# A change to a kernel

A Trainium2 kernel in raw Bass for eight cores. Each change is traced through the code before it is run; then its result is given, and at the end why.

## The inputs

From the reference program:

~~~python
kernel_name = 'mk_seq_postln_d1_jaxref_1024_9dcb24'
def setup_inputs(seed: int = 0):
    np.random.seed(seed)
    _w = jnp.asarray
    def _L0_attn_setup():
        import jax, jax.numpy as jnp
        import numpy as np
        B, S, D = (4, 2048, 1024)
        key = jax.random.key(seed)
        k1, k2 = jax.random.split(key)
        x = jax.random.normal(k1, (B, S, D), dtype=jnp.float32)
        W = jax.random.normal(k2, (2 * D, D), dtype=jnp.float32) * 0.02
        return {'x': x, 'W': W}
    _L0_attn_in = _L0_attn_setup()
    def _L0_ffn_setup():
        import jax, jax.numpy as jnp
        import numpy as np
        DIM = 1024
        def _reference_tuple_inner(x, W_r, W_k, W_v, mu_r, mu_k):
            B, T, C = x.shape
            x_prev = jnp.concatenate([jnp.zeros((B, 1, C), x.dtype), x[:, :-1, :]], axis=1)
            xr = mu_r * x + (1.0 - mu_r) * x_prev
            xk = mu_k * x + (1.0 - mu_k) * x_prev
            r = jax.nn.sigmoid(jnp.einsum('btc,dc->btd', xr, W_r))
            k = jnp.einsum('btc,dc->btd', xk, W_k)
            k_act = jnp.square(jax.nn.relu(k))
            out = r * jnp.einsum('btc,dc->btd', k_act, W_v)
            new_state = x[:, -1, :]
            return (out, new_state)
        key = jax.random.key(seed)
        ks = jax.random.split(key, 6)
        B, T, C = (8, 2048, DIM)
        x = jax.random.normal(ks[0], (B, T, C), dtype=jnp.float32)
        s = 1.0 / np.sqrt(C)
        W_r = jax.random.uniform(ks[1], (C, C), jnp.float32, -s, s)
        W_k = jax.random.uniform(ks[2], (C, C), jnp.float32, -s, s)
        W_v = jax.random.uniform(ks[3], (C, C), jnp.float32, -s, s)
        mu_r = jax.random.uniform(ks[4], (C,), jnp.float32)
        mu_k = jax.random.uniform(ks[5], (C,), jnp.float32)
        return {'x': x, 'W_r': W_r, 'W_k': W_k, 'W_v': W_v, 'mu_r': mu_r, 'mu_k': mu_k}
    _L0_ffn_in = _L0_ffn_setup()
    _d = {
        "L0_attn_x": _L0_attn_in["x"],
        "L0_attn_W": _L0_attn_in["W"],
        "L0_ffn_W_r": _L0_ffn_in["W_r"],
        "L0_ffn_W_k": _L0_ffn_in["W_k"],
        "L0_ffn_W_v": _L0_ffn_in["W_v"],
        "L0_ffn_mu_r": _L0_ffn_in["mu_r"],
        "L0_ffn_mu_k": _L0_ffn_in["mu_k"],
    }
    _x0 = _d["L0_attn_x"]
    _d["L0_attn_x"] = jax.random.normal(jax.random.fold_in(jax.random.key(seed), 1), (8, 2048, 1024), dtype=_x0.dtype)
    del _x0
    return _d
~~~

## The kernel

This version passes the check below. Parts that the changes do not touch are left out, as marked.

~~~python
import contextlib
import itertools
import numpy as np
import concourse.bass as bass
import concourse.mybir as mybir
from concourse.bass_utils import run_bass_kernel_spmd
F32 = mybir.dt.float32
BF16 = mybir.dt.bfloat16
AF = mybir.ActivationFunctionType
ALU = mybir.AluOpType
AX = mybir.AxisListType
S, D = 2048, 1024
# ... lines 13 to 16 left out
KB = 1024
# ... lines 18 to 22 left out
POS = {q: p for p, q in enumerate(ORDER)}
def build_program():
    nc = bass.Bass("TRN2", target_bir_lowering=False)
    def din(name, shape):
        return nc.dram_tensor(name, shape, F32, kind="ExternalInput").ap()
# ... lines 28 to 33 left out
    y_d = nc.dram_tensor("y", [S, D], F32, kind="ExternalOutput").ap()
    x1_d = nc.dram_tensor("x1", [S, D], F32, kind="Internal").ap()
    x1t_d = nc.dram_tensor("x1t", [D, S + 128], F32, kind="Internal").ap()
    wc_d = nc.dram_tensor("wc", [3, 2, 7, 512, 512], BF16, kind="Internal").ap()
    ka_d = nc.dram_tensor("ka", [D, S], F32, kind="Internal").ap()
    r_d = nc.dram_tensor("r", [S, D], F32, kind="Internal").ap()
    q_d = nc.dram_tensor("q", [D, S], F32, kind="Internal").ap()
    s0_d = nc.dram_tensor("s0", [128, 8192], BF16, kind="Internal").ap()
    vs_d = nc.dram_tensor("vs", [2, 2, 128, 4096], BF16, kind="Internal").ap()
# ... lines 43 to 48 left out
    oA, oB, oC, oD, oE, oF, oG = 0, 32 * KB, 64 * KB, 96 * KB, 128 * KB, 160 * KB, 176 * KB
    oST = 192 * KB
    oX = oST + NST * STG_B + 16
    oM = oX + 4 * KB
    XT = [hilo("XT0", 8, 512, oA), hilo("XT1", 8, 512, oB), hilo("XT2", 8, 512, oC), hilo("XT3", 8, 512, oE)]
    V = [hilo("V0", 4, 1024, oA + 16 * KB), hilo("V1", 4, 1024, oB + 16 * KB),
         hilo("V2", 4, 1024, oC + 16 * KB), hilo("V3", 4, 1024, oF)]
    XQ = [hilo("XQ0", 8, 512, oE + 16 * KB), hilo("XQ1", 8, 512, oE),
          hilo("XQ2", 8, 512, oE + 16 * KB), hilo("XQ3", 8, 512, oG)]
    STA = at("STA", [128, NST * 516], F32, oST)
    STG = [STA[:, i * 516:i * 516 + 513] for i in range(NST)]
    FOUR = [STA.rearrange("p (s w) -> p s w", w=516)[:, 0:4, 0:512],
            at("STB", [128, 2048], F32, oB + 16 * KB).rearrange("p (s w) -> p s w", w=512)]
    XS1 = at("XS1", [128, 4096], F32, oE + 16 * KB).rearrange("p (s w) -> p s w", w=512)
    def slots(name, offs):
        return [at(f"{name}{m}", [128, 4096], BF16, o).rearrange("p (h c w) -> p h c w", h=2, w=512)
                for m, o in enumerate(offs)]
    WQ = [[at(f"WQ{i}{n}", [128, 1024], BF16, (oD + i * 4 * KB if i < 6 else oB + i * 4 * KB) + e * 2 * KB)
           for e, n in enumerate("HL")] for i in range(NCH)]
    def two(name, off):
        return at(name, [128, 8192], BF16, off).rearrange("p (m h c w) -> p m h c w", m=2, h=2, w=512)
    WY01, WY36, WY45 = two("WY01", oF), two("WY36", oE + 16 * KB), two("WY45", oC + 16 * KB)
    WY = [WY01[:, 0], WY01[:, 1], slots("WY2", [oD + 24 * KB])[0], WY36[:, 0], WY45[:, 0], WY45[:, 1], WY36[:, 1]]
    WKS = [at(f"WKS{n}", [128, 512], F32, (oC, oE)[n // 8] + n % 8 * 2 * KB) for n in range(16)]
    SBF = [at(f"SBF{e}", [128, 8192], BF16, o) for e, o in enumerate([oD, oG])]
    SB = [[tuple(b[:, p * 2048 + h * 1024:p * 2048 + (h + 1) * 1024].rearrange("p (m w) -> p m w", w=256)
                 for h in range(2)) for p in range(4)] for b in SBF]
    QSN = [at(f"QSN{i}", [128, 512], F32, oD + 16 * KB + i * 2 * KB) for i in range(3)]
    QOUT = [at(f"QOUT{i}", [128, 512], F32, o) for i, o in enumerate([oD + 22 * KB, oX, oX + 2 * KB])]
    QFIRST = [at(f"QFIRST{i}", [128, 512], F32, oE + i * 2 * KB) for i in range(8)]
    HL = [at(f"HL{i}", [128, 1024], BF16, oB + 24 * KB + i * 2 * KB).rearrange("p (h w) -> p h w", w=512)
          for i in range(4)]
    WS = [at(f"WS{i}", [128, 2048], F32, oG + i * 8 * KB).rearrange("p (s w) -> p s w", w=512) for i in range(2)]
    PROB = at("PROB", [128, 2048], F32, oD)
    PROBS = at("PROBS", [128, 512], F32, oD + 28 * KB)
    PH = [at(f"PH{i}", [128, 1024], BF16, o) for i, o in enumerate([oD + 24 * KB, oD + 26 * KB, oST + 4 * STG_B])]
    PT = [at(f"PT{i}", [128, 1024], BF16, o)
          for i, o in enumerate([oD + 8 * KB, oD + 10 * KB, oD + 30 * KB, oX, oX + 2 * KB])]
    Z = [at(f"Z{i}", [128, 1024], F32, oD + 12 * KB + i * 4 * KB) for i in range(2)]
    XTS = [at(f"XTS{i}", [128, 512], F32, oD + 20 * KB + i * 2 * KB) for i in range(2)]
    def several(name, n, w, off):
        return at(name, [128, n * w], BF16, off).rearrange("p (m w) -> p m w", w=w)
# ... lines 91 to 104 stand in the diff
    AC = [[(seven(f"AC{b}{p}H", 256, o), seven(f"AC{b}{p}L", 256, o + 3584)) for p, o in enumerate(offs)]
          for b, offs in enumerate([[oD + 24 * KB, oC + 8 * KB, oC + 15 * KB, oC + 22 * KB],
                                    [oE, oE + 7 * KB, oB + 8 * KB, oB + 15 * KB]])]
    TP = [at(f"TP{i}", [128, 1024], F32, o) for i, o in enumerate([oD + 4 * KB, oB, oB + 4 * KB, oD + 16 * KB])]
    SU = [at(f"SU{i}", [128, 1024], F32, o) for i, o in enumerate([oX, oD])]
    SN = [at(f"SN{i}", [128, 512], F32, o) for i, o in enumerate([oE + 14 * KB, oC + 29 * KB, oD + 4 * KB])]
    OUT = [at(f"OUT{i}", [128, 512], F32, o) for i, o in enumerate([oD + 6 * KB, oB + 22 * KB, oST + 4 * STG_B])]
    RR = [at(f"RR{i}", [128, 1024], F32, oA + o * KB) for i, o in enumerate([0, 4, 24, 28, 8, 12])]
    X1 = [at(f"X1_{i}", [128, 1024], F32, o)
          for i, o in enumerate([oA + 16 * KB, oA + 20 * KB, oB + 24 * KB, oB + 28 * KB, oD + 8 * KB, oD + 12 * KB])]
# ... lines 115 to 136 left out
    ZERO = at("ZERO", [128, 512], F32, oC + 24 * KB)
    PS = [nc.alloc_psum_tensor(f"ps{i}", [128, 512], F32).ap() for i in range(8)]
    stack = contextlib.ExitStack()
    def sem(name):
        return stack.enter_context(nc.semaphore(name))
    ld_c = sem("ld_c")
    ld_x0 = [sem(f"ld_x0{i}") for i in range(2)]
    ld_h = [sem(f"ld_h{i}") for i in range(2)]
    ld_f = [sem(f"ld_f{i}") for i in range(2)]
    ld_st = [sem(f"ld_st{i}") for i in range(NST)]
# ... lines 147 to 157 stand in the diff
    ld_pt = [sem(f"ld_pt{i}") for i in range(5)]
    st_o = [sem(f"st_o{i}") for i in range(3)]
    ld_r, ld_x1, st_y = ([sem(f"{n}{i}") for i in range(NROW)] for n in ("ld_r", "ld_x1", "st_y"))
    pe_p, pe_s, pe_t, pe_pv = sem("pe_p"), sem("pe_s"), sem("pe_t"), sem("pe_pv")
    pe_m = {m: sem(f"pe_m{m}") for m in range(1, 8)}
    pe_v = sem("pe_v")
    v_step, v_st, v_p, v_pt = sem("v_step"), sem("v_st"), sem("v_p"), sem("v_pt")
    v_negm, v_z, v_var, v_x1 = sem("v_negm"), sem("v_z"), sem("v_var"), sem("v_x1")
    v_wp, v_ts, v_w, v_mx, v_ac = sem("v_wp"), sem("v_ts"), sem("v_w"), sem("v_mx"), sem("v_ac")
    v_k, v_x, v_xs, v_sl = sem("v_k"), sem("v_x"), sem("v_xs"), sem("v_sl")
    vv = sem("vv")
    a_k, a_x, a_t, a_s, a_q, av_u1 = sem("a_k"), sem("a_x"), sem("a_t"), sem("a_s"), sem("a_q"), sem("av_u1")
    v_c = {k: sem(f"v_c{k}") for k in (11, 22, 21, 12)}
    v_u = {k: sem(f"v_u{k}") for k in (2, 3, 4)}
    v_last = sem("v_last")
    v_rm, v_y, v_init = sem("v_rm"), sem("v_y"), sem("v_init")
    a_st, a_p, a_pt, a_exp, a_xt = sem("a_st"), sem("a_p"), sem("a_pt"), sem("a_exp"), sem("a_xt")
    a_w, a_mx, a_ac, a_u1, a_y = sem("a_w"), sem("a_mx"), sem("a_ac"), sem("a_u1"), sem("a_y")
    a_re, a_ka, a_sig = sem("a_re"), sem("a_ka"), sem("a_sig")
    a_sm, a_nm, a_sq = sem("a_sm"), sem("a_nm"), sem("a_sq")
    g_rs, g_nb, g_s, g_add = sem("g_rs"), sem("g_nb"), sem("g_s"), sem("g_add")
    g_step = sem("g_step")
# ... lines 180 to 182 left out
    CH = []
    N = {}
    def add(name, items):
        N[name] = (len(CH), len(CH) + len(items))
# ... lines 187 to 191 left out
    def mixed(x):
        tt, p = 3 - x % 16 // 4, x % 4
        add(f"m{x}", [("m", x1t_d[c * 128:(c + 1) * 128, tt * 512 + 127:tt * 512 + 640], 2 * x + e)
                      for e, c in enumerate((p + 4, p))])
# ... lines 196 to 198 left out
    add("xq1a", [xs(q_d, 1, cc, XQ[1]) for cc in range(4)])
    add("xq1b", [xs(q_d, 1, cc, XQ[1]) for cc in range(4, 8)])
    for x in range(32):
        mixed(x)
    def ring_place(n):
        return n % NST if n < N["m0"][0] else (n - N["m0"][0]) % 4
    PLACE, NTH, OLD, last, times = [], [], [], {}, {}
    for n in range(len(CH)):
        i = ring_place(n)
        PLACE.append(i)
        OLD.append(last.get(i))
        last[i] = n
        times[i] = times.get(i, 0) + 1
        NTH.append(times[i])
    def landed(wait, n):
        wait(ld_st[PLACE[n]], 16 * NTH[n])
    n_plain = list(itertools.accumulate(1 if c[0] == "st" else 0 for c in CH))
    def plain(n):
# ... lines 217 to 232 stand in the diff
        return FOURS.index([f for f in FOURS if f[0:3] == (kind, a, half)][0])
    def four_landed(wait, n):
        wait(ld_f[FOURS[n][3]], 64 * NTH4[n])
    def pieces(k):
        kind, u = WU[k]
        if kind == "u" and u >= EARLY:
            return WS[u % 2]
        return FOUR[FOURS[four(kind, u)][3]]
    def x_at(t, p, kind="x"):
        if t == 1 and kind == "x":
            return XS1[:, p * 2:p * 2 + 2, :]
        n = four(kind, t, p // 2)
# ... lines 245 to 247 left out
    SORDER = [(0, "x"), (3, "x"), (2, "s"), (1, "s")]
    def s_unit(i):
        t, kind = SORDER[i // 4]
        return t, i % 4, kind
# ... lines 252 to 256 left out
    def plain_parts(k):
        kind, p = WU[k]
        if kind == "wv":
            return [((0, 2), WY01[:, :, 0, p, :], WY01[:, :, 1, p, :]),
                    ((2, 3), WY[2][:, 0, p, :], WY[2][:, 1, p, :])]
        h, l = UO_P[uo_at(p)]
        return [((0, 3), h, l)]
    def sums_parts(k):
        kind, p = WU[k]
        if kind == "wv":
            return [((0, 2), WY36[:, :, 0, p, :], WY36[:, :, 1, p, :]),
                    ((2, 4), WY45[:, :, 0, p, :], WY45[:, :, 1, p, :])]
        h, l = UO_T[uo_at(p)]
        return [((0, 4), h, l)]
    def span(src, ab):
        return src[:, ab[0], :] if ab[1] - ab[0] == 1 else src[:, ab[0]:ab[1], :]
    WPOS = (0, 1, 2, 3, 5, 6, 4)
# ... lines 274 to 314 left out
    def q_out(n):
        return QFIRST[n] if n < 8 else QOUT[1 + n % 2]
    def G(q):
        return q // 4 + 1
    def first(q):
        return sum(G(p) for p in ORDER[:POS[q]])
# ... lines 321 to 324 left out
    def after(q):
        return ORDER[POS[q] + 1] if POS[q] < 15 else None
# ... lines 327 to 340 left out
    def there(q, g):
# ... lines 342 to 344 left out
        while p is not None and (G(p) <= g or (p > 3) != (q > 3)):
# ... lines 346 to 348 left out
    for k in range(40):
        i = k % 5 if k < first(7) else k % 2
        j = k % 2 if k < first(7) else 2
        PTI.append(i)
        OLDPT.append(lastt.get(i))
        NPT.append(1 if OLDPT[k] is None else NPT[OLDPT[k]] + 1)
        PHI.append(j)
        OLDPH.append(lasth.get(j))
# ... lines 357 to 383 left out
        elif k in (6, 7, 5):
# ... lines 385 to 397 left out
    def pair_free(wait, x):
# ... lines 399 to 404 left out
        elif x >= 4:
            wait(pe_s, 40)
        elif x > 0:
            wait(v_ac, 2 * x)
        else:
            wait(v_pt, first(8) + 3)
    def sync_program(sy):
        def load_pieces(u):
            if u < EARLY + 2:
                sy.wait_ge(pe_s, first(12) + 4)
            else:
                sy.wait_ge(v_w, ku(u) - 1)
            for k, d in enumerate(unit_of(u)):
                sy.dma_start(out=WS[u % 2][:, k, :], in_=d).then_inc(ld_u[u % 2], 16)
        def load(n):
            if OLD[n] is not None:
# ... lines 421 to 425 left out
            elif PLACE[n] == 0:
                sy.wait_ge(v_w, ku(6) + 1)
            dst = STG[PLACE[n]] if CH[n][0] == "m" else STG[PLACE[n]][:, 0:512]
            sy.dma_start(out=dst, in_=CH[n][1]).then_inc(ld_st[PLACE[n]], 16)
        def loads(name, a=0, b=None):
            n0, n1 = N[name]
            for n in range(n0 + a, n1 if b is None else n0 + b):
# ... lines 433 to 438 left out
        def load_four(n):
            kind, i, half, q = FOURS[n]
            if n > 1:
                kind0, i0, half0, _ = FOURS[OLD4[n]]
                if kind0 == "x" and i0 == 2:
                    sy.wait_ge(v_x, x_done(i0, 2 * half0 + 1))
                elif kind0 in ("x", "s"):
                    sy.wait_ge(v_sl, s_done(i0, half0))
                else:
                    sy.wait_ge(v_w, WU.index((kind0, i0)) + 1)
            if kind in ("x", "s"):
                src = [x_rows(i, c) for p in (2 * half, 2 * half + 1) for c in (p, p + 4)]
            elif kind == "wv":
                src = quarters(wv_d, i)
            else:
                src = unit_of(i)
            for k, d in enumerate(src):
                sy.dma_start(out=FOUR[q][:, k, :], in_=d).then_inc(ld_f[q], 16)
        def load_v(t):
            for h in range(2):
                dst = V[t][h].rearrange("p c w -> p (c w)")
                sy.dma_start(out=dst, in_=vs_d[t - 2, h, :, :]).then_inc(ld_v[t - 2], 16)
        def load_half(s, m, h, done):
            src = wc_d[s, h, WPOS[m], :, :].rearrange("(c p) w -> p c w", p=128)
            sy.dma_start(out=W[s][m][:, h], in_=src).then_inc(done, 16)
        def load_slot(s, m, done):
            for h in range(2):
                load_half(s, m, h, done)
        def load_unit(x):
            if x < 32:
                for n in range(*N[f"m{x}"]):
# ... lines 470 to 474 left out
            for e, c in enumerate((p + 4, p)):
                sy.dma_start(out=tp(x)[:, e * 512:(e + 1) * 512],
                             in_=ka_d[c * 128:(c + 1) * 128, t0:t0 + 512]).then_inc(ld_t[tp_at(x) - 1], 16)
        def store_out(o):
            b, (i, j, u) = o // 8, QUARTERS[o % 8]
            t0 = tokens(2 * b) + i * 256
            if b < 4:
                sy.wait_ge(a_ka, o + 1)
                r0 = j * 512 + u * 256
                dst = ka_d[r0:r0 + 256, t0:t0 + 256].rearrange("(t p) s -> p t s", p=128)
                sy.dma_start(out=dst, in_=OUT[o % 3].rearrange("p (t s) -> p t s", s=256)).then_inc(st_o[o % 3], 16)
            else:
                sy.wait_ge(a_sig, o - 32 + 1)
                dst = r_d[t0 + u * 128:t0 + u * 128 + 128, j * 512:(j + 1) * 512]
                sy.dma_start(out=dst, in_=OUT[o % 3]).then_inc(st_o[o % 3], 16)
# ... lines 490 to 511 left out
        for i, cc in enumerate(CC):
            sy.dma_start(out=FOUR[i // 4][:, i % 4, :], in_=x_rows(0, cc)).then_inc(ld_x0[i] if i < 2 else ld_k[i + 1], 16)
            load_k(2 * i)
            load_k(2 * i + 1)
        for p in range(4):
            for e in range(2):
                sy.dma_start(out=XS1[:, 2 * p + e, :], in_=x_rows(1, p + 4 * e)).then_inc(ld_h[p // 2], 16)
        sy.dma_start(out=IDN, in_=ident_d).then_inc(ld_c, 16)
        sy.dma_start(out=MASK, in_=mask_d).then_inc(ld_c, 16)
        sy.dma_start(out=MUR, in_=mur_d).then_inc(ld_c, 16)
# ... lines 522 to 534 stand in the diff
            sy.wait_ge(st_v[i], 64)
        sy.wait_ge(pe_v, v_made(7, 7))
        load_v(2)
        sy.wait_ge(pe_v, v_made(7, 2))
        load_v(3)
        loads("xq0", 5)
        loads("xq2", 0, 5)
        def turn(q, g):
            k, w = first(q) + g, wid(q, g)
            sy.wait_ge(v_pt, k + 1)
            if OLDPT[k] is not None:
                sy.wait_ge(pe_pv, OLDPT[k] + 1)
            sy.dma_start_transpose(out=PT[PTI[k]][:, 0:2 * w].rearrange("p (c s) -> p c s", s=128),
                                   in_=PH[PHI[k]][:, 0:2 * w]).then_inc(ld_pt[PTI[k]], 16)
        for q in ORDER:
            for g in range(G(q)):
                turn(q, g)
            if q in UNIT_A and UNIT_A[q] + 2 < 12:
                load_pieces(UNIT_A[q] + 2)
# ... lines 554 to 565 stand in the diff
                    sy.wait_ge(st_xt[i], 16 * (POS[11] + 1))
                sy.wait_ge(st_zero, 32)
                load_unit(0)
                load_unit(1)
            elif q == 8:
                load_slot(0, 0, ld_w[0])
                load_slot(0, 4, ld_w[0])
            elif q == 7:
                load_unit(2)
# ... lines 575 to 582 stand in the diff
                    sy.wait_ge(st_xt[i], 16 * (POS[7] + 1))
                load_unit(4)
                load_slot(0, 3, ld_wm)
            elif q == LAST:
                load_slot(0, 6, ld_wg)
                load_slot(0, 2, ld_wg)
        for x in (5, 6, 7):
            load_unit(x)
        for b in range(12):
            s = b // 4
            for u in range(2):
# ... lines 594 to 603 left out
                def store(k):
                    store_out(8 * b + k)
                    if k in (0, 2, 3, 5, 6) and b % 4 < 3:
                        i = 5 * (b % 4) + (0, 2, 3, 5, 6).index(k)
                        if i == 0 and b == 0:
                            sy.wait_ge(pe_pv, 40)
                            sy.wait_ge(pe_s, 40)
# ... lines 611 to 651 left out
    def gpsimd_program(gp):
        done = [0]
        def step(ins):
            ins.then_inc(g_step, 1)
            done[0] += 1
            gp.wait_ge(g_step, done[0])
        def load_z(q):
            gp.dma_start(out=Z[POS[q] % 2], in_=xtok_d[q * 128:(q + 1) * 128, :]).then_inc(ld_z[POS[q] % 2], 16)
        def rstd(m):
            if 16 <= m < 31:
                gp.wait_ge(a_sq, m - 15)
                if m >= 18:
                    gp.wait_ge(a_y, m - 17)
                step(gp.tensor_scalar(VE[m % 2], SQ[m % 2], 1.0 / D, EPS, op0=ALU.mult, op1=ALU.add))
            else:
                gp.wait_ge(v_var, m + 1 if m < 16 else 17)
            gp.tensor_tensor(RS[m % 2], VE[m % 2], NEGH, op=ALU.pow).then_inc(g_rs, 1)
            if 16 <= m < 31:
                gp.wait_ge(g_rs, m + 1)
                gp.tensor_tensor(NB[m % 2], NM[m % 2], RS[m % 2], op=ALU.mult).then_inc(g_nb, 1)
        def sums(x):
            if x < 32:
                gp.wait_ge(v_mx, 2 * x + 2)
            else:
                keys_landed(gp.wait_ge, x)
            if x < 5:
                if x > 0:
                    gp.wait_ge(v_ac, 2 * x)
                else:
                    gp.wait_ge(pe_pv, max(k for k in range(first(7)) if PTI[k] > 2) + 1)
            elif x == 5:
                gp.wait_ge(v_pt, 40)
            else:
                gp.wait_ge(v_ac, 2 * (x - 1))
            a12, a22, a11, a21 = (tp(x)[:, k * 256:(k + 1) * 256] for k in range(4))
            s1, s2, s3, s4 = (su(x)[:, k * 256:(k + 1) * 256] for k in range(4))
            step(gp.tensor_tensor(s1, a21, a22, op=ALU.add))
            gp.tensor_tensor(s3, a11, a21, op=ALU.subtract)
            step(gp.tensor_tensor(s2, s1, a11, op=ALU.subtract))
            gp.tensor_tensor(s4, a12, s2, op=ALU.subtract).then_inc(g_s, 1)
        adds = [0]
        def residual(b, k):
            i, j, u = QUARTERS[k]
            g = 4 * (b - 8) + 2 * u + 1 - i
            c = slice(j * 512, (j + 1) * 512)
            gp.wait_ge(ld_x1[g % NROW], 16 * (g // NROW + 1))
            adds[0] += 1
            gp.wait_ge(v_rm, adds[0])
            gp.tensor_tensor(X1[g % NROW][:, c], X1[g % NROW][:, c], RR[g % NROW][:, c], op=ALU.add).then_inc(g_add, 1)
        def wc_at(u, h, a, b):
            p = u % 4
            return wc_d[u // 4, h, a:b, p * 128:(p + 1) * 128, :].rearrange("m p w -> p m w")
# ... lines 704 to 714 stand in the diff
            gp.dma_start(out=s0_d[:, c], in_=SBF[1][:, c]).then_inc(st_s0, 16)
        gp.wait_ge(v_init, 1)
        for i in range(2):
# ... lines 718 to 723 stand in the diff
            store_plain(u)
            store_sums(u)
        gp.wait_ge(pe_v, v_made(7, 3))
        load_z(ORDER[0])
        gp.wait_ge(v_p, 32)
        load_z(ORDER[1])
        for m, q in enumerate(ORDER):
            x = MIXES[after(q)] if after(q) in MIXES else None
# ... lines 732 to 735 left out
            gp.wait_ge(v_x1, m + 1)
            gp.dma_start(out=x1_d[q * 128:(q + 1) * 128, :], in_=Z[m % 2]).then_inc(st_x1[m % 2], 16)
            for i in range(2):
                gp.wait_ge(a_xt, 2 * m + i + 1)
                dst = x1t_d[i * 512:(i + 1) * 512, (q + 1) * 128:(q + 2) * 128].rearrange("(c p) s -> p c s", p=128)
                gp.dma_start(out=dst, in_=XTS[i].rearrange("p (c s) -> p c s", s=128)).then_inc(st_xt[i], 16)
            if m < 14:
                gp.wait_ge(st_x1[m % 2], 16 * (m // 2 + 1))
# ... lines 744 to 749 stand in the diff
            b, k, y = 8 + t // 2, 4 * (t % 2), 36 + 2 * t
            if y + 1 < 48:
                sums(y + 1)
            residual(b, k)
            if t > 0:
                rstd(2 * t + 14)
                rstd(2 * t + 15)
            residual(b, k + 1)
# ... lines 758 to 764 left out
    def tensor_program(te):
# ... lines 766 to 788 left out
        for i, cc in enumerate(CC):
# ... lines 790 to 799 left out
        for t in range(1, 4):
            x = XT[t]
            for j in range(8):
                te.wait_ge(a_q, 8 * (t - 1) + j + 1)
                for i, cc in enumerate(CC):
# ... lines 805 to 808 left out
        def product_v(v, k):
# ... lines 810 to 822 left out
            elif v == 0 and k == 6:
                te.wait_ge(v_w, WU.index(("wv", 3)) + 1)
# ... lines 825 to 839 left out
        def scores(blocks):
            for q, g in blocks:
                if (q, g) in ((15, 0), (11, 0), (7, 0), (3, 0)):
                    staged(N[{15: "xq3", 11: "xq2", 7: "xq1b", 3: "xq0"}[q]][1] - 1)
# ... lines 844 to 846 left out
                if p is not None:
                    te.wait_ge(a_exp, first(p) + g + 1)
# ... lines 849 to 855 left out
                mm.then_inc(pe_s, 1)
        def flip_x(q, i):
# ... lines 858 to 863 left out
            elif q == 3 and i == 0:
                te.wait_ge(a_exp, first(2) + 1)
            elif q == 14:
                te.wait_ge(a_exp, first(1 - i) + 1)
# ... lines 868 to 913 left out
        for q in ORDER:
# ... lines 915 to 934 left out
            for g in range(n):
# ... lines 936 to 943 left out
                turned(te.wait_ge, first(q) + g)
                pt = PT[PTI[first(q) + g]]
# ... lines 946 to 968 left out
    def vector_program(ve):
        done = [0]
        def step(ins):
            ins.then_inc(v_step, 1)
            done[0] += 1
            ve.wait_ge(v_step, done[0])
# ... lines 975 to 993 left out
        def t_sums(k):
# ... lines 995 to 999 left out
            done[0] += 2
            ve.wait_ge(v_step, done[0])
            step(ve.tensor_tensor(b22, b22, b11, op=ALU.subtract))
            ve.tensor_tensor(b21, b21, b22, op=ALU.subtract).then_inc(v_ts, 1)
        def low_sums(k):
# ... lines 1005 to 1007 left out
            ins.then_inc(v_w, 1)
# ... lines 1009 to 1015 left out
        def s_sums(i):
            t, p, kind = s_unit(i)
            x = x_at(t, p, kind)
            if kind == "x":
                ve.wait_ge(v_x, x_done(t, p))
            else:
                four_landed(ve.wait_ge, four(kind, t, p // 2))
            a11, a21, a12, a22 = x[:, 0, 0:256], x[:, 0, 256:512], x[:, 1, 0:256], x[:, 1, 256:512]
            ve.tensor_tensor(a22, a21, a22, op=ALU.add).then_inc(v_step, 1)
            ve.tensor_tensor(a21, a11, a21, op=ALU.subtract).then_inc(v_step, 1)
            done[0] += 2
            ve.wait_ge(v_step, done[0])
            step(ve.tensor_tensor(a11, a22, a11, op=ALU.subtract))
            ve.tensor_tensor(a12, a12, a11, op=ALU.subtract).then_inc(v_xs, 1)
        def low_s(i):
            hi, lo = s_into(i)
            ve.wait_ge(a_s, i + 1)
            minus(lo.rearrange("p (e m) w -> p e (m w)", e=2), hi.rearrange("p (e m) w -> p e (m w)", e=2),
                  x_at(*s_unit(i))).then_inc(v_sl, 1)
# ... lines 1035 to 1039 left out
            if v > 0:
                ve.wait_ge(vv, v_summed(v - 1, 12))
            add_v(QSN[1], QSN[0], vbank(v, 6), vv)
        def vu3(v):
            ve.wait_ge(pe_v, v_made(v, 7))
            ve.wait_ge(vv, v_summed(v, "u2"))
            add_v(QSN[2], QSN[1], vbank(v, 7), vv)
        def v_sum(v, c):
# ... lines 1048 to 1054 stand in the diff
            ve.wait_ge(vv, v_summed(v, "u3"))
            add_v(QOUT[o], QSN[1 if c == 12 else 2], vbank(v, k), vv)
        def low_v(v, c):
            m = 4 * v + TIMES_V.index(c)
            hi, lo = v_into(m)
            ve.wait_ge(a_p, m + 1)
            minus(lo, hi, vbank(v, 2) if c == 11 else QOUT[(22, 21, 12).index(c)]).then_inc(v_p, 1)
        ve.memset(ZERO, 0.0).then_inc(v_init, 1)
        ve.memset(NEGH, -0.5)
        ve.memset(CONST0.ap(), 0.0).then_inc(v_init, 1)
        for i in range(8):
# ... lines 1066 to 1068 left out
            if i in (4, 6):
                low_s(i // 2 - 2)
            if i in (2, 4, 6):
                s_sums(i // 2 - 1)
        def weights(k):
            low_plain(k)
            t_sums(k)
            low_sums(k)
        low_x(1, 0)
        low_x(1, 1)
        low_s(2)
        s_sums(3)
        low_x(1, 2)
        low_x(1, 3)
        low_s(3)
        for p in range(4):
            low_x(2, p)
        for k in range(3):
            weights(k)
        for half in range(2):
            low_x(3, 2 * half)
            low_x(3, 2 * half + 1)
            s_sums(4 + 2 * half)
# ... lines 1092 to 1129 stand in the diff
            if v == 6:
                low_st(*half_of("xq3", 4, 8))
            v_sum(v, 21)
            low_v(v, 21)
            v_sum(v, 12)
        low_v(7, 12)
        low_st(*N["xq0"])
        def row_max(q, g):
            w = wid(q, g)
            ve.wait_ge(pe_s, first(q) + g + 1)
# ... lines 1140 to 1145 left out
        def low_p_t(q, g):
            k, w = first(q) + g, wid(q, g)
# ... lines 1148 to 1150 left out
        def inv_sum(q):
            ve.wait_ge(a_exp, first(q) + G(q))
# ... lines 1153 to 1155 left out
        def variance(m, src, eps):
            for h in range(2):
                st = ve.bn_stats(BN[:, 6 * h:6 * h + 6], src[:, h * 512:(h + 1) * 512])
# ... lines 1159 to 1165 left out
        def attn_rows(q):
            m = POS[q]
            ve.wait_ge(ld_z[m % 2], 16 * (m // 2 + 1))
            ve.wait_ge(pe_pv, first(q) + G(q))
# ... lines 1170 to 1177 left out
        def mix(x):
            mu1 = MUK1 if x < 16 else MUR1
            for e, n in enumerate(range(*N[f"m{x}"])):
# ... lines 1181 to 1202 left out
        for q in ORDER:
            prev, nxt = before(q), after(q)
            early = nxt is not None and nxt not in ended(SCORES[q])
            if prev is not None:
# ... lines 1207 to 1209 left out
            for i, (c, g) in enumerate(SCORES[q]):
                row_max(c, g)
                if i == 0:
                    low_probs(q, 2, 4)
                    if prev is not None:
# ... lines 1215 to 1219 left out
                    if q in UNIT_A:
                        low_plain(ku(UNIT_A[q]))
                        t_sums(ku(UNIT_A[q]))
                if i == 1 and q in UNIT_A:
                    low_sums(ku(UNIT_A[q]))
# ... lines 1225 to 1232 left out
            if nxt is not None and not early:
                low_probs(nxt, 0, at_once(nxt))
            if q in CASTS:
                low_st(*CASTS[q])
            if q in MIXES:
                mix(MIXES[q])
            if nxt is not None:
# ... lines 1240 to 1340 left out
    def scalar_program(sc):
# ... lines 1342 to 1344 left out
                sc.copy(CH[n][2], STG[PLACE[n]][:, 0:512]).then_inc(a_st, 1)
        def flat(t, a, b):
            return t[:, a:b, :].rearrange("p m w -> p (m w)")
        def high_k(n):
            i, h = n // 2, n % 2
            sc.wait_ge(ld_k[k_sem(n)], 16 if n < 2 else 32 if n < 4 else 48)
            sc.copy(WQ[i][0][:, h * 512:(h + 1) * 512], WKS[n]).then_inc(a_k, 1)
# ... lines 1352 to 1357 stand in the diff
            if kind == "u" and u >= EARLY:
                sc.wait_ge(ld_u[u % 2], 64 * ((u - EARLY) // 2 + 1))
            else:
                four_landed(sc.wait_ge, four(kind, u))
            for ab, hi, lo in plain_parts(k):
                ins = sc.copy(hi, span(pieces(k), ab))
            ins.then_inc(a_w, 1)
        def high_t(k):
            kind, u = WU[k]
# ... lines 1367 to 1370 left out
            elif kind == "u" and nth_there(u) > 1:
                sc.wait_ge(st_wt[uo_at(u)], 32 * (nth_there(u) - 1))
# ... lines 1373 to 1380 left out
                sc.wait_ge(ld_k[i + 1], 48)
            sc.copy(XT[0][0][:, CC[i], :], FOUR[i // 4][:, i % 4, :]).then_inc(a_x, 1)
        def high_x(t, p):
            if t == 1:
                sc.wait_ge(ld_h[p // 2], 64)
            else:
                four_landed(sc.wait_ge, four("x", t, p // 2))
# ... lines 1388 to 1395 stand in the diff
            if i == 4:
                sc.wait_ge(st_s0, 64)
            elif i == 8:
                sc.wait_ge(pe_p, 32)
            elif i == 12:
                sc.wait_ge(pe_v, v_made(1, 3))
            sc.wait_ge(v_xs, i + 1)
            hi = s_into(i)[0].rearrange("p (e m) w -> p e (m w)", e=2)
            sc.copy(hi, x_at(*s_unit(i))).then_inc(a_s, 1)
# ... lines 1405 to 1417 stand in the diff
                if n > a:
                    q_store(n - 1)
            q_store(b - 1)
        def copy_vu1(v):
            sc.wait_ge(pe_v, v_made(v, 1))
            if v > 0:
                sc.wait_ge(vv, v_summed(v - 1, "u2"))
            sc.copy(QSN[0], vbank(v, 1)).then_inc(av_u1, 1)
        def high_v(v, c):
# ... lines 1427 to 1435 left out
            elif m == 24:
                sc.wait_ge(st_wp[0], 32 * EARLY)
                sc.wait_ge(st_wt[0], 32 * EARLY)
            if c == 11:
                sc.wait_ge(pe_v, v_made(v, 2))
                src = vbank(v, 2)
            else:
                sc.wait_ge(vv, v_summed(v, c))
                src = QOUT[(22, 21, 12).index(c)]
            sc.copy(v_into(m)[0], src).then_inc(a_p, 1)
        def spill(m):
# ... lines 1447 to 1451 left out
            dst = vs_d[v_block(v) - 2, :, :, c0:c0 + 512].rearrange("h p w -> p h w")
            sc.dma_start(out=dst, in_=HL[m % 4]).then_inc(st_v[m % 4], 16)
        sc.wait_ge(v_init, 2)
        sc.copy(SM[0], NEGH)
        for i in range(8):
            high_x0(i)
            high_k(2 * i)
            high_k(2 * i + 1)
            if i in (3, 5):
                high_s(i // 2 - 1)
        high_x(1, 0)
        high_x(1, 1)
        high_s(2)
# ... lines 1465 to 1522 stand in the diff
            high_v(v, 11)
            spill(4 * v)
            if v == 6:
                high_st(*half_of("xq3", 4, 8))
            high_v(v, 21)
            spill(4 * v + 1)
        high_v(7, 12)
        sc.wait_ge(pe_v, v_made(7, 4))
        high_st(*N["xq0"])
        def expo(q, g):
# ... lines 1533 to 1536 left out
            if p is not None:
                sc.wait_ge(v_pt, first(p) + g + 1)
            sc.activation(out=prob(q, g), in_=place(q, g), func=AF.Exp, bias=NEGM[POS[q] % 3], scale=1.0,
                          accum_out=Z4[POS[q] % 3][:, g:g + 1]).then_inc(a_exp, 1)
        def high_p_t(q, g):
            k, w = first(q) + g, wid(q, g)
            sc.wait_ge(a_exp, k + 1)
            if OLDPH[k] is not None:
                turned(sc.wait_ge, OLDPH[k])
            if k == first(7):
                sc.wait_ge(v_st, plain(N["xq1b"][1] - 1))
# ... lines 1548 to 1553 left out
        def scale(x):
            mu = MUK if x < 16 else MUR
            pair_free(sc.wait_ge, x)
            for e, n in enumerate(range(*N[f"m{x}"])):
# ... lines 1558 to 1561 left out
        def high_pieces(x):
            b, p = x // 4, x % 4
            if x == 0:
                turned(sc.wait_ge, first(7) - 1)
                turned(sc.wait_ge, first(7) - 2)
            elif x == 1:
                sc.wait_ge(pe_pv, first(8) + 3)
            elif x == 4:
                sc.wait_ge(pe_s, 40)
# ... lines 1571 to 1587 left out
            for g in range(a, min(b, G(q))):
                high_p_t(q, g)
        def softmax(blocks, nxt):
            chunks = ended(blocks)
            if nxt is not None and nxt not in chunks:
                high_probs(nxt, 0, 2)
            for c in chunks:
                for g in range(G(c)):
# ... lines 1596 to 1608 stand in the diff
            high_probs(q, 2, 4)
            if q in UNIT_A:
                high_plain(ku(UNIT_A[q]))
            if prev in MIXES:
                high_sums(MIXES[prev])
            if q == 3:
                rows_t(15, 0)
            elif q in (13, 0, 12):
                for i in range(2):
                    rows_t({13: 14, 0: 13, 12: 1}[q], i)
# ... lines 1619 to 1626 stand in the diff
            if q in MIXES:
                scale(MIXES[q])
            if G(q) > 1 and q < 15:
                rows_t(prev, 0)
                rows_t(prev, 1)
            elif q == 3:
                rows_t(15, 1)
            if q == 12:
                sc.wait_ge(pe_s, first(12) + 4)
            if q in CASTS:
                high_st(*CASTS[q])
            if q != LAST:
                high_probs(after(q), at_once(after(q)), 2)
            if q in MIXES:
                high_pieces(MIXES[q])
        scale(4)
        scale(5)
        def copy_u1(n):
            sc.wait_ge(pe_m[1], n + 1)
            if n > 0:
# ... lines 1647 to 1738 left out
~~~

## The check

Each version is built for the chip and then run in the instruction-level simulator with its race detector on. The run must end, and the outputs must be finite and agree with the reference within bounds. A version can fail by a data race, a semaphore race, a deadlock, NaN or inf, wrong values, a read of memory that it has not written, or a refusal by the build. The simulator fills memory that was never written with NaN and refuses most reads of bytes that still belong to an earlier tile.

## Change 1, to the kernel above

~~~diff
--- before.py
+++ after.py
@@ -91,14 +91,14 @@
     def seven(name, w, off):
         return several(name, 7, w, off)
     UO_P = [[several(f"UOP{i}{h}", 3, 512, o + e * 3 * KB) for e, h in enumerate("HL")]
-            for i, o in enumerate([oA + 16 * KB, oF])]
+            for i, o in enumerate([oA + 16 * KB, oE, oF])]
     UO_T = [[several(f"UOT{i}{h}", 4, 512, o + 6 * KB + e * 4 * KB) for e, h in enumerate("HL")]
-            for i, o in enumerate([oA + 16 * KB, oF])]
+            for i, o in enumerate([oA + 16 * KB, oE, oF])]
     EARLY = 7
     def uo_at(u):
-        return 0 if u < EARLY else 1
+        return 0 if u < EARLY else 1 if u == EARLY else 2
     def nth_there(u):
-        return u + 1 if u < EARLY else u - EARLY + 1
+        return u + 1 if u < EARLY else 1 if u == EARLY else u - EARLY
     WA = slots("WA", [oE + 16 * KB, oE + 24 * KB, oG + 8 * KB, oF + 8 * KB, oC, oF, oG])
     WB = slots("WB", [oA, oA + 8 * KB, oD + 16 * KB, oA + 24 * KB, oA + 16 * KB, oB + 24 * KB, oD + 8 * KB])
     W = [WA, WB, WA]
@@ -147,11 +147,11 @@
     ld_k = [sem(f"ld_k{i}") for i in range(9)]
     ld_v, ld_u = ([sem(f"{n}{i}") for i in range(2)] for n in ("ld_v", "ld_u"))
     ld_s0, st_s0 = sem("ld_s0"), sem("st_s0")
-    st_q = [sem(f"st_q{i}") for i in range(2)]
+    st_q, st_r = sem("st_q"), [sem(f"st_r{i}") for i in range(2)]
     st_v = [sem(f"st_v{i}") for i in range(4)]
     ld_z, st_x1, st_xt = ([sem(f"{n}{i}") for i in range(2)] for n in ("ld_z", "st_x1", "st_xt"))
     st_zero = sem("st_zero")
-    st_wp, st_wt = ([sem(f"{n}{i}") for i in range(2)] for n in ("st_wp", "st_wt"))
+    st_wp, st_wt = ([sem(f"{n}{i}") for i in range(3)] for n in ("st_wp", "st_wt"))
     ld_w = [sem(f"ld_w{i}") for i in range(3)]
     ld_wg, ld_wm = sem("ld_wg"), sem("ld_wm")
     ld_t = [sem(f"ld_t{i}") for i in range(3)]
@@ -217,16 +217,17 @@
         return n_plain[n]
     def half_of(name, a, b):
         return N[name][0] + a, N[name][0] + b
-    CASTS = {12: N["xq1a"], 11: N["xq1b"]}
+    CASTS = {11: N["xq1a"], 10: N["xq1b"]}
     MIXES = {ORDER[11 + x]: x for x in range(4)}
     FOURS = [("x", 0, 0, 0), ("x", 0, 1, 1), ("x", 2, 0, 0), ("x", 2, 1, 1), ("wv", 0, 0, 0), ("wv", 1, 0, 1),
              ("wv", 2, 0, 0), ("x", 3, 0, 1), ("x", 3, 1, 0), ("wv", 3, 0, 1), ("u", 0, 0, 0), ("u", 1, 0, 1),
-             ("u", 2, 0, 0), ("u", 3, 0, 1), ("s", 2, 0, 0), ("s", 2, 1, 1), ("u", 4, 0, 0), ("s", 1, 0, 1),
-             ("s", 1, 1, 0), ("u", 5, 0, 0), ("u", 6, 0, 0)]
+             ("s", 2, 0, 0), ("s", 2, 1, 1), ("u", 2, 0, 0), ("u", 3, 0, 1), ("s", 1, 0, 0), ("s", 1, 1, 1),
+             ("u", 4, 0, 0), ("u", 5, 0, 0), ("u", 6, 0, 0)]
     OLD4 = [max((m for m in range(n) if FOURS[m][3] == FOURS[n][3]), default=None) for n in range(len(FOURS))]
     NTH4 = [sum(1 for m in range(2, n + 1) if FOURS[m][3] == FOURS[n][3]) for n in range(len(FOURS))]
     WU = [f[0:2] for f in FOURS if f[0] in ("wv", "u")] + [("u", u) for u in range(EARLY, 12)]
-    UNIT_A = {11: 7, 10: 8, 9: 9, 8: 10, 7: 11}
+    UNIT_A = {12: 7, 11: 8, 10: 9, 9: 10, 8: 11}
+    UNIT_V = {0: 2, 1: 3, 3: 4, 4: 5, 5: 6}
     def ku(u):
         return WU.index(("u", u))
     def four(kind, a, half=0):
@@ -522,13 +523,14 @@
         sy.dma_start(out=MUK, in_=muk_d).then_inc(ld_c, 16)
         for n in range(2, 19):
             load_four(n)
-        load_four(19)
         sy.wait_ge(st_s0, 64)
         sy.wait_ge(pe_v, v_made(3, 3))
         sy.dma_start(out=SBF[0], in_=s0_d).then_inc(ld_s0, 16)
+        load_four(19)
         load_four(20)
+        sy.wait_ge(st_q, 128)
         for i in range(2):
-            sy.wait_ge(st_q[i], 16 * 16)
+            sy.wait_ge(st_r[i], 16 * 12)
         loads("xq3")
         loads("xq0", 0, 5)
         for i in range(4):
@@ -554,12 +556,12 @@
             if q == 13:
                 loads("xq2", 5)
             elif q == 0:
+                load_pieces(EARLY)
+                load_pieces(EARLY + 1)
+            elif q == 12:
                 loads("xq1a")
                 loads("xq1b", 0, 1)
-            elif q == 12:
-                load_pieces(EARLY)
-                load_pieces(EARLY + 1)
-            elif q == 11:
+            elif q == 10:
                 loads("xq1b", 1)
             elif q == 9:
                 for i in range(2):
@@ -575,8 +577,8 @@
                 load_slot(0, 1, ld_w[0])
             elif q == 6:
                 load_unit(3)
-                sy.wait_ge(st_wp[1], 32 * nth_there(11))
-                sy.wait_ge(st_wt[1], 32 * nth_there(11))
+                sy.wait_ge(st_wp[2], 32 * nth_there(11))
+                sy.wait_ge(st_wt[2], 32 * nth_there(11))
                 load_slot(0, 5, ld_wm)
             elif q == 5:
                 for i in range(2):
@@ -704,11 +706,11 @@
         def store_plain(u):
             gp.wait_ge(v_wp, ku(u) + 1)
             for h in range(2):
-                gp.dma_start(out=wc_at(u, h, 0, 3), in_=UO_P[0][h]).then_inc(st_wp[0], 16)
+                gp.dma_start(out=wc_at(u, h, 0, 3), in_=UO_P[uo_at(u)][h]).then_inc(st_wp[uo_at(u)], 16)
         def store_sums(u):
             gp.wait_ge(v_w, ku(u) + 1)
             for h in range(2):
-                gp.dma_start(out=wc_at(u, h, 3, 7), in_=UO_T[0][h]).then_inc(st_wt[0], 16)
+                gp.dma_start(out=wc_at(u, h, 3, 7), in_=UO_T[uo_at(u)][h]).then_inc(st_wt[uo_at(u)], 16)
         def store_s0(p):
             gp.wait_ge(v_sl, p + 1)
             c = slice(p * 2048, (p + 1) * 2048)
@@ -718,6 +720,7 @@
             dst = x1t_d[i * 512:(i + 1) * 512, 0:128].rearrange("(c p) s -> p c s", p=128)
             gp.dma_start(out=dst, in_=ZERO.rearrange("p (c s) -> p c s", s=128)).then_inc(st_zero, 16)
         gp.wait_ge(v_init, 2)
+        gp.wait_ge(v_w, 1)
         for p in range(4):
             store_s0(p)
         for u in range(EARLY):
@@ -744,6 +747,9 @@
                 load_z(ORDER[m + 2])
             if x is not None:
                 sums(x)
+            if after(q) in UNIT_A:
+                store_plain(UNIT_A[after(q)])
+                store_sums(UNIT_A[after(q)])
         for x in range(6, 37):
             sums(x)
         for t in range(8):
@@ -1048,7 +1054,7 @@
             k = {22: 5, 21: 4, 12: 3}[c]
             o = (22, 21, 12).index(c)
             if v == 0 and o > 0:
-                ve.wait_ge(st_q[o - 1], 16 * 16)
+                ve.wait_ge(st_r[o - 1], 16 * 12)
             elif v > 0:
                 ve.wait_ge(v_p, 4 * (v - 1) + TIMES_V.index(c) + 1)
             ve.wait_ge(pe_v, v_made(v, k))
@@ -1092,38 +1098,39 @@
             s_sums(5 + 2 * half)
             low_s(4 + 2 * half)
             low_s(5 + 2 * half)
-        for k in range(3, 8):
+        for k in range(3, 6):
             weights(k)
         for i in range(8, 12):
             s_sums(i)
         for v in range(8):
-            k = {1: ku(4), 4: ku(5), 5: ku(6)}.get(v)
-            i = {2: 12, 3: 14}.get(v)
+            k = ku(UNIT_V[v]) if v in UNIT_V else None
             if v > 0:
                 low_v(v - 1, 12)
             else:
-                low_s(8)
-                low_s(9)
+                for i in range(8, 12):
+                    low_s(i)
+            if v == 2:
+                s_sums(12)
+                s_sums(13)
             if k is not None:
                 low_plain(k)
-            if i is not None:
-                s_sums(i)
-                s_sums(i + 1)
             vu2(v)
+            if v == 2:
+                low_s(12)
+                low_s(13)
             if k is not None:
                 t_sums(k)
-            if i is not None:
-                low_s(i)
             vu3(v)
             v_sum(v, 22)
-            if i is not None:
-                low_s(i + 1)
+            if v == 2:
+                s_sums(14)
+                s_sums(15)
             low_v(v, 22)
             if k is not None:
                 low_sums(k)
-            if v == 0:
-                low_s(10)
-                low_s(11)
+            if v == 2:
+                low_s(14)
+                low_s(15)
             elif v == 6:
                 low_st(*half_of("xq3", 0, 4))
             low_v(v, 11)
@@ -1352,6 +1359,8 @@
         def high_plain(k):
             kind, u = WU[k]
             if kind == "u" and u == EARLY:
+                sc.wait_ge(pe_s, first(12) + 4)
+            elif kind == "u" and u == EARLY + 1:
                 sc.wait_ge(pe_pv, first(12) + 4)
             elif kind == "u" and nth_there(u) > 1:
                 sc.wait_ge(st_wp[uo_at(u)], 32 * (nth_there(u) - 1))
@@ -1388,8 +1397,7 @@
             if t == 2 and p == 0:
                 sc.wait_ge(v_k, 16)
             elif t == 3 and p == 0:
-                for e in range(2):
-                    sc.wait_ge(st_q[e], 64)
+                sc.wait_ge(st_q, 128)
             hi = XT[t][0].rearrange("p (e c) w -> p e c w", e=2)[:, :, p, :]
             sc.copy(hi, x_at(t, p)).then_inc(a_x, 1)
         def high_s(i):
@@ -1405,13 +1413,13 @@
         def q_evict(n):
             sc.wait_ge(pe_p, n + 1)
             if n >= 10:
-                sc.wait_ge(st_q[n % 2], 16 * (n // 2))
+                sc.wait_ge(st_r[n % 2], 16 * (n // 2 - 4))
             sc.copy(q_out(n), PS[n % 8]).then_inc(a_q, 1)
         def q_store(n):
             sc.wait_ge(a_q, n + 1)
             t, j = n // 8, n % 8
             dst = q_d[j * 128:(j + 1) * 128, t * 512:(t + 1) * 512]
-            sc.dma_start(out=dst, in_=q_out(n)).then_inc(st_q[n % 2], 16)
+            sc.dma_start(out=dst, in_=q_out(n)).then_inc(st_q if n < 8 else st_r[n % 2], 16)
         def q_tiles(a, b):
             for n in range(a, b):
                 q_evict(n)
@@ -1465,58 +1473,57 @@
         high_x(1, 2)
         high_x(1, 3)
         high_s(3)
-        q_tiles(0, 8)
+        for n in range(8):
+            q_evict(n)
         for p in range(4):
             high_x(2, p)
-        def weights(k):
+        def weights(k, a, b, c):
             high_plain(k)
+            q_tiles(a, b)
             high_t(k)
-        weights(0)
-        q_tiles(8, 10)
-        weights(1)
-        q_tiles(10, 13)
-        weights(2)
-        q_tiles(13, 15)
+            q_tiles(b, c)
+        weights(0, 8, 9, 10)
+        for n in range(4):
+            q_store(n)
+        weights(1, 10, 11, 12)
+        for n in range(4, 8):
+            q_store(n)
+        weights(2, 12, 13, 14)
         high_x(3, 0)
         high_x(3, 1)
         high_s(4)
+        q_tiles(14, 15)
         high_s(5)
+        q_tiles(15, 16)
         high_x(3, 2)
         high_x(3, 3)
         high_s(6)
+        q_tiles(16, 17)
         high_s(7)
-        q_tiles(15, 17)
-        weights(3)
-        q_tiles(17, 19)
-        weights(4)
-        q_tiles(19, 21)
-        weights(5)
-        q_tiles(21, 23)
-        weights(6)
-        q_tiles(23, 25)
-        weights(7)
-        q_tiles(25, 32)
+        weights(3, 17, 18, 19)
+        weights(4, 19, 20, 21)
+        weights(5, 21, 23, 24)
+        q_tiles(24, 32)
         for v in range(8):
-            k = {1: ku(4), 4: ku(5), 5: ku(6)}.get(v)
-            i = {2: 12, 3: 14}.get(v)
+            k = ku(UNIT_V[v]) if v in UNIT_V else None
             if v > 0:
                 high_v(v - 1, 12)
                 spill(4 * v - 2)
             else:
-                high_s(8)
-                high_s(9)
+                for i in range(8, 12):
+                    high_s(i)
             copy_vu1(v)
+            if v == 2:
+                high_s(12)
+                high_s(13)
             if k is not None:
                 high_plain(k)
                 high_t(k)
-            if i is not None:
-                high_s(i)
-                high_s(i + 1)
             spill(4 * v - 1)
             high_v(v, 22)
-            if v == 0:
-                high_s(10)
-                high_s(11)
+            if v == 2:
+                high_s(14)
+                high_s(15)
             elif v == 6:
                 sc.wait_ge(pe_v, v_made(5, 3))
                 high_st(*half_of("xq3", 0, 4))
@@ -1596,13 +1603,6 @@
                     expo(c, g)
                     if c == nxt and g == min(1, G(c) - 1):
                         high_probs(c, 0, at_once(c))
-        def store_unit(u):
-            sc.wait_ge(v_w, ku(u) + 1)
-            p = u % 4
-            for h in range(2):
-                for a, b, src, done in ((0, 3, UO_P, st_wp), (3, 7, UO_T, st_wt)):
-                    dst = wc_d[u // 4, h, a:b, p * 128:(p + 1) * 128, :].rearrange("m p w -> p m w")
-                    sc.dma_start(out=dst, in_=src[1][h]).then_inc(done[1], 16)
         softmax(FIRST, 15)
         for q in ORDER:
             prev = before(q)
@@ -1619,8 +1619,6 @@
             if q in UNIT_A:
                 high_t(ku(UNIT_A[q]))
             softmax(SCORES[q], after(q))
-            if q in UNIT_A:
-                store_unit(UNIT_A[q])
             if q == 13:
                 sc.wait_ge(pe_s, first(0) + 1)
                 high_st(*N["xq2"])
~~~

### Trace

1. The diff in order.
- UO_P/UO_T: a third staging place. Place 0 is oA+16K, place 1 is now oE, place 2 is oF. `uo_at` gives units 0-6 → 0, 7 → 1, 8-11 → 2.
- Semaphores: `st_q` becomes one, `st_r[2]` is added, `st_wp`/`st_wt` grow to three.
- CASTS move to q=11 and q=10. FOURS is reordered, UNIT_A moves one block earlier, UNIT_V is added.
- Sync: waits on `st_q` 128 and `st_r` 192, the s0 reload precedes `load_four(19)`, and the `load_pieces(7)`, `load_pieces(8)` and xq1 loads move. The q==6 waits use index 2.
- GpSimd: stores use `uo_at(u)`, an added `v_w` wait, and late unit stores per block.
- Vector: `st_r` waits, weights 3-5, units and s-sums in the v loop.
- Scalar: a new gate for unit 7, q evictions split from stores, weights interleaved, `store_unit` removed.

2. q stores. n=0..7 give 8×16=128 on `st_q`, and every wait asks for 128. n=8..31 are 24 stores, 12 per parity, so 16*12=192 fits. n=10 waits `st_r[0]` ≥ 16*(5-4)=16, which is store 8. n=31 waits 16*11, its eleven predecessors. Each eviction from n=10 on waits for the previous store of its parity, so increments on `st_r` cannot mix. QFIRST (oE) is overwritten by `high_x(3,0)` only after `st_q` 128, and the eight `q_store` calls stand earlier in the scalar stream. Closed.

3. FOURS. Entries 12 and 13 (s2) wait for u0 and u1 by `v_w`. 14 (u2) and 15 (u3) wait for the s2 halves by `v_sl`. 16 and 17 (s1) wait for u2 and u3. 18 waits for s1 half 0, 19 for u4, 20 for u5. Vector does u0 and u1 at k=4,5, `s_sums(8..11)`, `low_s(8..11)` at v=0, then u2. At v=1 comes u3, at v=2 s1, at v=3 u4. Is there a cycle? Sync loads 18 after `low_s` of the first s1 pair at v=2. The s0 reload then waits `v_made(3,3)`, and 19 is needed only at v=4. None found.

4. v=2 pairing. Scalar: `copy_vu1`, `high_s(12)`, `high_s(13)`, `high_v(22)`, `high_s(14)`, `high_s(15)`. Vector: `s_sums(12)`, `s_sums(13)`, `vu2`, `low_s(12)`, `low_s(13)`, `vu3`, `v_sum(22)`, `s_sums(14)`, `s_sums(15)`, `low_v(22)`, `low_s(14)`, `low_s(15)`. Each wait has its producer earlier in the other stream. Closed.

5. Block order. The `rows_t` lines (14 at 13, 13 at 0, 1 at 12, and `prev` besides for G>1) fit 15, 3, 14, 2, 13, 1, 0, 12, 11, 10, 9, 8, 7, 6, 5, 4. That gives first(12)=16 and first(7)=32, with 40 groups in all. Sync now waits `pe_s` ≥ 20 after the turns of q=0. Block 12's scores must be complete before its row maximum, hence before `turn(12, ...)`, so no later turn seems needed. SCORES is left out, so this closes by that argument only.

6. GpSimd's late stores. At the end of the iteration before 12 it waits `v_wp` and `v_w` for unit 7. Vector makes these in iteration 12 at i=0 and i=1, after the `v_x1` that GpSimd has already consumed. `load_z(ORDER[m + 2])` is issued before the stores, so Vector does not starve. No cycle appears.

7. Place 2 (oF). Unit 8 waits `pe_pv` first(12)+4, so V3 is dead. Unit 9 has nth_there 2 and waits `st_wp[2]` 32. Sync at q==6 waits 32*4=128 on `st_wp[2]` and `st_wt[2]`, which covers units 8-11. Closed.

8. Place 1 (oE). UOP1 covers oE to +6K and UOT1 +6K to +14K. Its sole user is unit 7, written in iteration 12 and stored by GpSimd: `gp.dma_start(out=wc_at(u, h, 0, 3), in_=UO_P[uo_at(u)][h]).then_inc(st_wp[uo_at(u)], 16)`, with the sums likewise on `st_wt[1]`. What occupies oE next? `XQ[1]` is `hilo("XQ1", 8, 512, oE)`, 16 KiB over the same bytes. It is filled from the staging chunks by `high_st(*CASTS[q])` and `low_st`, now at q=11 for xq1a and q=10 for xq1b. Which wait stands between the store's reads and those writes?

9. Waits that name index 1. `high_plain` waits `st_wp[uo_at(u)]` only when `nth_there(u) > 1`, and for place 1 only nth 1 exists. `high_t` has the same test. `m == 24` waits index 0. Sync at q==6 now waits index 2. In the printed lines nothing waits `st_wp[1]` or `st_wt[1]` any more.

10. Could another chain order it? The xq1a loads in sync go out after `turn(12, ...)` into the STG ring and do not look at the stores. Scalar's q=11 cast follows `softmax(SCORES[11], ...)` and `ld_st`. GpSimd's later waits on `st_x1` pass on through no signal that Scalar awaits before its q=11 cast. The Trainium skill's DMA page says DMAs through one engine or queue are not ordered by it and that only the full completion semaphore proves the transfer is over. Vector's `v_w` precedes the store and says nothing of its end.

11. Left-out lines: three lines precede the copy in `high_st`, and some of `load` and `low_st` are hidden. They are unchanged by the diff. Index 1 formerly meant oF with units 7-11, whose first store came at the former q=11 after the former xq1a cast at q=12, so a wait there for unit 7 would not have fitted the old order. The removed sync wait at q==6 on index 1 was a printed one.

12. A second consequence: unit 7 of `wc_d` (s=1, p=3) is read later by `load_half` on sync. Formerly the q==6 wait on `st_wp[1]` 32*5 covered all of units 7-11. Now it names 8-11, and no printed line waits for unit 7's own counts before that read.

13. Moved casts: block 7's scores wait for xq1b, now cast at q=10. They would need a lookahead of three blocks to precede it, which is unlikely. The five loads after `turn(12, ...)` need ring slots freed by the xq2 cast at q=13. No fault is shown.

14. Weighing. Counts, reorderings and gates close except unit 7's stores: their reads of oE against the XQ1 casts. Between these reads and the casts stands no printed wait on completion. In time the store would usually finish well before the cast, so values would likely be right, but the detector should see two unordered accesses. Forecast: a data race at oE.

Verdict before the run: it fails with a data race (chance of passing: 12 in 100).

### Result

The version failed with a data race.

~~~text
RaceCondition: Single-core race (core 0)
WRITE(XQ1H_61) without proper synchronization with prior op READ(UOP1H_144) that updates st_wp1 to 16, but this WRITE only waited on st_wp1 >= 0. The prior op is SDMA packets on SWDGE queue 0 (qPoolDynamic) engines 0,1,2,3,4,5,6,7,8,9,10,11,12,13,14,15 (#64 on engine 0).
Prior Instruction I-1223 :  PL DMACopy out=[dt.bfloat16@wc_set+3866624:[[512, 128], [262144, 3], [1, 512]]] in=[dt.bfloat16@UOP1H_144_set:[[1536, 128], [512, 3], [1, 512]]] queue=qPoolDynamic mode=Copy oob_is_err=True cce_op=AluOpType.bypass single_packet=False ant_dge_precooked=False  update:S[st_wp1]+=16
Current Instruction I-11578 : ACT TensorCopy out=[dt.bfloat16@XQ1H_61_set:[[4096, 128], [1, 512]]] in=[dt.float32@STA_67_set+2064:[[2580, 128], [1, 512]]]  update:S[a_st]++1
~~~

## Trying a fix

Step 8 found this fault: GpSimd's unit 7 store reads `UOP1H` at `oE` and raises `st_wp[1]`, while Scalar's q=11 cast writes `XQ1H` with `st_wp1` never awaited. Scalar must await both stores' full counts of 32. Step 12's `wc_d` read likely needs the same counts on sync.

~~~diff
--- before.py
+++ after.py
@@ -578,4 +578,7 @@
             elif q == 6:
                 load_unit(3)
+                for i in range(1, 2):
+                    sy.wait_ge(st_wp[i], 32 * nth_there(EARLY))
+                    sy.wait_ge(st_wt[i], 32 * nth_there(EARLY))
                 sy.wait_ge(st_wp[2], 32 * nth_there(11))
                 sy.wait_ge(st_wt[2], 32 * nth_there(11))
@@ -1632,4 +1635,7 @@
             if q == 12:
                 sc.wait_ge(pe_s, first(12) + 4)
+            elif q == 11:
+                sc.wait_ge(st_wp[1], 32 * nth_there(EARLY))
+                sc.wait_ge(st_wt[1], 32 * nth_there(EARLY))
             if q in CASTS:
                 high_st(*CASTS[q])
~~~

Two halves add 16 each, so both counts end at 32. Scalar's wait precedes all writes of `XQ[1]`, and Vector's low halves likely follow through `a_st`. Vector finishes unit 7 in iteration 12 and GpSimd stores it without needing Scalar's q=11 cast, so no cycle appears. Sync's waits cover `wc_d`. A second fault behind left-out lines, such as the moved casts' ring order, remains the main risk. Chance of passing: 77 in 100.

The patched version passed the check.

The pass confirms the cure at `oE`: Scalar's q=11 cast can no longer overlap unit 7's stores. The patched version was not run on a chip. That `wc_d` "needs the same counts on sync" is not shown. Scalar's waits already precede its later probabilities, from which `turn` likely inherits the order through `v_pt`; then sync's two waits are redundant. The new place stays.

## Why change 1 failed

The rule is the DMA page of the Trainium skill: only the full completion count shows that a transfer is over. A wait on the count that Vector raises before the store says nothing of the store's reads. Before the change no unit was staged at `oE`: units 7 to 11 used `oF`, so the XQ1 cast met no store there. A chip is exposed too, since the cast could overwrite bytes that the DMA has yet to read and put wrong weights in `wc_d`; whether it would in practice is not run.

The trace in hindsight. The forecast was right. Steps 8 to 10 decided it. Step 12's concern was not named by the message: sync had no direct wait for unit 7's stores, but whether the failing version ordered the later weight load in another way was not tested. In the patched version sync waits for both counts at q=6. Step 5 rested on the left-out SCORES, step 11 on the left-out lines of `high_st`, and step 13 guessed with "unlikely". The result settles step 11's doubt for the reported cast: no hidden line there waited on `st_wp[1]`. The pass leaves steps 5 and 13 without a reported fault.

To carry over. When a staging buffer moves onto bytes that another tensor takes over later, list every wait on its store's semaphore and check that one for the full count precedes the new occupant's first write, most of all for a place used once, where a reuse test such as `nth_there(u) > 1` never fires.
